# A change to a kernel

A Trainium2 kernel in raw Bass. Each change is traced through the code before it is run; then its result is given, and at the end why.

## The inputs

The reference program's inputs, by name, type and shape:

~~~text
x: float32 [64, 64, 256]
ctx_2048: float32 [64, 64, 256]
L0_xattn_Wg: float32 [32, 64]
L0_xattn_bg: float32 [32]
L0_xattn_Wtheta: float32 [32, 64]
L0_xattn_btheta: float32 [32]
L0_xattn_Wphi: float32 [32, 64]
L0_xattn_bphi: float32 [32]
L0_xattn_Wz: float32 [64, 32]
L0_xattn_bz: float32 [64]
L0_xattn_gamma: float32 [64]
L0_xattn_beta: float32 [64]
L1_xattn_ln1_w: float32 [256]
L1_xattn_ln1_b: float32 [256]
L1_xattn_ln2_w: float32 [256]
L1_xattn_ln2_b: float32 [256]
L1_xattn_maa_x: float32 [256]
L1_xattn_maa_w1: float32 [256, 160]
L1_xattn_maa_w2: float32 [5, 32, 256]
L1_xattn_maa_stack: float32 [5, 256]
L1_xattn_time_decay: float32 [256]
L1_xattn_decay_w1: float32 [256, 64]
L1_xattn_decay_w2: float32 [64, 256]
L1_xattn_faaaa: float32 [32, 8]
L1_xattn_Wr: float32 [256, 256]
L1_xattn_Wk: float32 [256, 256]
L1_xattn_Wv: float32 [256, 256]
L1_xattn_Wg: float32 [256, 256]
L1_xattn_Wo: float32 [256, 256]
L1_xattn_gn_w: float32 [256]
L1_xattn_gn_b: float32 [256]
L1_xattn_ffn_maa_k: float32 [256]
L1_xattn_ffn_maa_r: float32 [256]
L1_xattn_ffn_Wk: float32 [256, 256]
L1_xattn_ffn_Wr: float32 [256, 256]
L1_xattn_ffn_Wv: float32 [256, 256]
~~~

## The kernel

This version passes the check below. Parts that the changes do not touch are left out, as marked.

~~~python
from contextlib import ExitStack
import concourse.bass as bass
from concourse import mybir
F32 = mybir.dt.float32
ALU = mybir.AluOpType
ACT = mybir.ActivationFunctionType
AX = mybir.AxisListType
P = 128
WARM_0, WARM_1, WARM_A, WARM_B, WARM_C, WARM_D = 8, 2, 2, 2, 6, 17
B, C, T, CI = 64, 64, 256, 32
L, E, H, S = C, T, 32, 8
EPS = 1e-5
PAIRS = B // 2
QUADS = B // 4
NB = 8
CHUNKS = B // NB
TOK = NB * L
# ... lines 18 to 24 stand in the diff
WR, WK, WV, WG, WO, FK, FR, FV = range(8)
C_PROD, C_SELF, C_ONES, C_AVG, C_HALF, C_ID = 0, 8, 9, 10, 11, 12
ONES, AVG, HALF, ID = 0, 1, 2, 3
def wait(eng, sem, value):
    if isinstance(value, int) and value <= 0:
        return
    eng.wait_ge(sem, value)
# ... lines 32 to 35 left out
def keep_warm(nc, lhs, rhs, bank, count):
    for _ in range(count):
        nc.tensor.matmul(bank[:, 0:T], lhs, rhs, start=True, stop=True)
def attention(nc, sem, t, d):
# ... lines 40 to 46 stand in the diff
    s_thph, s_gzr = sem("thetaphi_ready"), sem("gz_ready")
# ... lines 48 to 57 left out
    with ctx:
        def sb(name, shape):
            return ctx.enter_context(nc.sbuf_tensor(name, shape, F32))
# ... lines 61 to 82 left out
        def _(sp):
            def load_pair(pi, p):
                sp.dma_start(x2[p][:, :], d["x"][pi, :, :]).then_inc(s_xin[p], 16)
                sp.dma_start(c2[p][:, :], d["ctx"][pi, :, :]).then_inc(s_xin[p], 16)
            load_pair(0, 0)
            for dst, src in ((wg, d["Wg"]), (wzT, d["WzT"]), (bg, d["bg"]), (bz, d["bz"]), (bth, d["bth"]),
                             (bph[2 * CI:4 * CI, :], d["bph"])):
                sp.dma_start(dst[:, :], src).then_inc(s_w, 16)
            sp.wait_ge(s_zero, 3)
            for b in range(2):
                sp.dma_start(bd_th[C * b:C * b + C, CI * b:CI * b + CI], d["WthT"]).then_inc(s_bd, 16)
# ... lines 94 to 100 stand in the diff
                    sp.dma_start(c2[p][:, :], d["ctx"][bass.ds(q * 2 + p, 1)].rearrange("a p f -> p (a f)")).then_inc(s_xin[p], 16)
            sp.dma_start(t["x_chunk"][:, :, :], d["x"][0:TILES].rearrange("a p f -> p a f")).then_inc(t["x_in"], 16)
        @block.gpsimd
# ... lines 104 to 116 stand in the diff
                pool.dma_start(t["gn_eh"][rows, :, :], d["vec"][e:P:S, GNW:GNB + 1, :]).then_inc(t["s_late"], 16)
            pool.wait_ge(t["s_late"], 16 * LATE)
# ... lines 119 to 122 left out
            s0 = t["s0"]
# ... lines 124 to 147 left out
        def _(pe):
# ... lines 149 to 201 left out
            def warm(count):
                keep_warm(nc, wyz[:, 0, 0:P], wyz[:, 0, :], ps_av[1], count)
# ... lines 204 to 213 left out
            pe.wait_ge(s_bd, 64)
            warm(WARM_1)
            pe.wait_ge(s_wcs, 3)
            pe.wait_ge(s_bd, 64)
            for n in range(-2, 5):
# ... lines 219 to 225 stand in the diff
                body(n, n % 2)
        @block.scalar
        def _(act):
            def exps(pi, p, e):
# ... lines 230 to 232 left out
                for i in range(2):
                    mm = nc.scalar.activation(pr[b][:, i, :], ps_f[e][:, T * i:T * i + T], ACT.Exp,
# ... lines 235 to 261 left out
            nc.scalar.copy(bd_gz[C:2 * C, C:2 * C], ps_gz[C:2 * C, 0:C]).then_inc(s_wcs, 1)
# ... lines 263 to 269 stand in the diff
                body(n, n % 2)
        @block.vector
        def _(dve):
# ... lines 273 to 312 left out
            nc.vector.tensor_scalar(bgb[:, :], ones[:, :], bg[:, 0:1], None, ALU.mult).then_inc(s_bgb, 1)
# ... lines 314 to 320 stand in the diff
                body(n, n % 2)
            dve.wait_ge(s_bn, PAIRS)
# ... lines 323 to 333 left out
        def warm(count):
            keep_warm(nc, t["cst"][:, ID, :], t["cst"][:, 0:2, :].rearrange("p a b -> p (a b)"), spare, count)
# ... lines 336 to 372 left out
def rwkv(nc, sem, t, d, out):
    wyz, cst, vec, wsq, low_w, xr_in = t["wyz"], t["cst"], t["vec"], t["wsq"], t["low_w"], t["x_chunk"]
# ... lines 375 to 379 left out
    st1, mv1_s, ln1_var, ln1_rstd, zn_ready = sem("ln1_stats"), sem("ln1_moments"), sem("ln1_var"), sem("ln1_rstd"), sem("zn_ready")
# ... lines 381 to 386 stand in the diff
    ruk_ready, head_sum, bonus_ready = sem("ruk_ready"), sem("head_sum_done"), sem("bonus_ready")
    kv_pool, kv_vector, col_ready, scanned, prod_ready, prod_used, att_done = sem("kv_by_pool"), sem("kv_by_vector"), sem("col_ready"), sem("scanned"), sem("prod_ready"), sem("prod_used"), sem("att_done")
    att_copied, att_sq, var_ln, gn_rstd, gn_scaled, ag_ready = sem("att_copied"), sem("att_squared"), sem("var_ln"), sem("gn_rstd"), sem("att_scaled"), sem("att_gated")
    x1_ready, st2, mv2_s, ln2_var, ln2_rstd, zn2_ready = sem("x1_ready"), sem("ln2_stats"), sem("ln2_moments"), sem("ln2_var"), sem("ln2_rstd"), sem("zn2_ready")
# ... lines 391 to 399 stand in the diff
              "dec1": (dec_tanh, 1, 1), "h0": (bonus_ready, 1, 2), "h1": (bonus_ready, 2, 2),
              "v0": (v_ready, 1, 2), "v1": (v_ready, 2, 2), "k0": (k_ready, 1, 2), "k1": (k_ready, 2, 2),
              "r0": (r_ready, 1, 2), "r1": (r_ready, 2, 2), "g0": (gate_ready, 1, 2), "g1": (gate_ready, 2, 2)}
    for j in range(5):
        A_READ[f"w{j}a"], A_READ[f"w{j}b"] = (mod_ready, 2 * j + 1, 10), (mod_ready, 2 * j + 2, 10)
    NA, NA_COUNT = len(A_ORDER), len(A_COUNT)
    C_ORDER = ["var0", "var1", "o0", "o1", "T0", "T1", "k0", "k1", "r0", "r1", "v0", "v1"]
    C_READ = {"var0": (var_ln, 1, 2), "var1": (var_ln, 2, 2), "o0": (x1_ready, 1, 2), "o1": (x1_ready, 2, 2),
# ... lines 408 to 417 stand in the diff
            return ctx.enter_context(nc.sbuf_tensor(name, shape, F32))
# ... lines 419 to 424 left out
        st1b, mv1, ve1, rs1 = sb("st1", [P, TILES, 6]), sb("mv1", [P, TILES, 2]), sb("ve1", [P, 2, TILES]), sb("rs1", [P, 2, TILES])
        st2b, mv2, ve2, rs2 = sb("st2", [P, TILES, 6]), sb("mv2", [P, TILES, 2]), sb("ve2", [P, 2, TILES]), sb("rs2", [P, 2, TILES])
        xn, xn2 = sb("xn", [P, EC * NB, L1]), sb("xn2", [P, EC * NB, L1])
# ... lines 428 to 430 left out
        t1 = sb("mix_t", [P, TOK])
        low_t = sb("low_t", [P, TOK])
        x5 = [sb(f"x5_{i}", [P, EC * NB, L]) for i in range(2)]
# ... lines 434 to 451 left out
        def bt(ap):
            return ap.rearrange("p (b t) -> p b t", t=L)
# ... lines 454 to 461 left out
        def a_at(n, name):
            body = a_body(n, name)
            if isinstance(body, int) and body in (-1, CHUNKS - 1):
                here = [x for x in A_COUNT if (x in OWN) == (body == CHUNKS - 1)]
                return (0 if body < 0 else CHUNKS * NA_COUNT - 2) + here.index(name) + 1
            return (body + 1) * NA_COUNT - 2 + A_COUNT.index(name) + 1
        def kv_at(n, h, q):
# ... lines 469 to 474 stand in the diff
        def _(sp):
            def load_x(n):
                wait(sp, z_ready, n)
                sp.dma_start(xr_in[:, :, :], d["x"][bass.ds(n * TILES, TILES)].rearrange("a p f -> p a f")).then_inc(x_in, 16)
            def spread_v(n, h):
                sp.wait_ge(v_ready, n * 2 + h + 1)
                wait(sp, prod_used, n * 4 + 2 * h - 2)
# ... lines 482 to 495 left out
            load_x(1)
# ... lines 497 to 503 stand in the diff
            store(CHUNKS - 1)
            sp.wait_ge(stored, 16 * CHUNKS + 16)
        @block.gpsimd
        def _(pool):
            def rstd(n, var_sem, sem_out, src, dst):
                pool.wait_ge(var_sem, n * 2 + 2)
                nc.gpsimd.tensor_tensor(dst[:, 0, :], src[:, 0, :], t["mhalf"][:, :], ALU.pow).then_inc(sem_out, 1)
                pool.wait_ge(sem_out, n * 2 + 1)
                nc.gpsimd.tensor_tensor(dst[:, 1, :], src[:, 1, :], dst[:, 0, :], ALU.mult).then_inc(sem_out, 1)
            def prev(n, shift_sem, sem_out, src, dst):
                wait(pool, shift_sem, n)
                for c in range(EC):
                    nc.gpsimd.tensor_copy(dst[:, NB * c:NB * c + NB, 0], src[:, c, bass.ds(n * NB, NB)]).then_inc(sem_out, 1)
            def b_kv(n, p, h, q):
                pool.wait_ge(v_spread[h], n * 16 * S + 16 * S)
                pool.wait_ge(k_ready, n * 2 + h + 1)
# ... lines 520 to 563 stand in the diff
                keep_warm(nc, ident, cst[:, 0:2, :].rearrange("p a b -> p (a b)"), att, count)
            def a_bank(n, name):
                g = A_ORDER.index(name)
                first = isinstance(n, int) and n == 0 and name not in OWN
# ... lines 568 to 571 left out
                s, i, count = A_READ[before]
# ... lines 573 to 592 left out
            def a_turn(n):
                pe.wait_ge(zn_ready, n * TILES + TILES)
                for c in range(EC):
                    turn(zn, a_bank, n, c).then_inc(a_done, 1)
            def a_mix(n):
                pe.wait_ge(xm_ready, n * 2 + 2)
                for name, lo, hi in (("m0", 0, P), ("m1", P, P + MIX)):
                    bank = a_bank(n, name)
                    for c in range(EC):
                        mm = nc.tensor.matmul(bank[0:hi - lo, :], t["w1"][:, c, lo:hi], xm[:, TOK * c:TOK * c + TOK],
                                              start=(c == 0), stop=(c == EC - 1))
                    mm.then_inc(a_done, 1)
# ... lines 605 to 632 stand in the diff
                pe.wait_ge(ruk_ready, n * 2 + h + 1)
                nc.tensor.matmul(a_bank(n, f"h{h}")[:, :], ones_head, bon[h][:, :], start=True, stop=True).then_inc(head_sum, 1)
            def b_reduce(n, h, q):
                pe.wait_ge(prod_ready, n * 4 + 2 * h + q + 1)
                if q == 0:
                    wait(pe, att_copied, n * 2 + h)
                for i in range(4):
                    mm = nc.tensor.matmul(att[32 * i:32 * i + 32, :], pick[:, q, :], vb[h][:, 2 * i + q, :],
                                          start=(q == 0), stop=False)
                mm.then_inc(prod_used, 1)
            def b_bonus(n, h):
                pe.wait_ge(bonus_ready, n * 2 + h + 1)
                nc.tensor.matmul(att[:, :], turn_eh, bon[h][:, :], start=False, stop=True).then_inc(att_done, 1)
            def c_var(n):
                for h in range(2):
                    pe.wait_ge(att_sq, n * 2 + h + 1)
                    nc.tensor.matmul(c_bank(n, f"var{h}")[:, :], avg_head, sq[h][:, :], start=True, stop=True).then_inc(c_done, 1)
# ... lines 650 to 670 left out
            def c_turn(n):
                pe.wait_ge(zn2_ready, n * TILES + TILES)
                for c in range(EC):
                    turn(zn2, c_bank, n, c).then_inc(c_done, 1)
            def c_key(n):
                pe.wait_ge(xk_ready, n * 2 + 2)
                for o in range(EC):
                    project(c_bank(n, f"k{o}"), FK, lambda c: zn2[:, TOK * c:TOK * c + TOK], o).then_inc(c_done, 1)
            def c_recept(n):
                pe.wait_ge(xr_ready, n * 2 + 2)
                rows(n, "r0", lambda c: xrr[:, c, :], FR)
                rows(n, "r1", lambda c: xrr[:, c, :], FR)
            def c_value(n):
# ... lines 684 to 757 stand in the diff
                act.wait_ge(x_in, n * 16 + 16)
                nc.scalar.activation(xr_in[:, :, :], xr_in[:, :, :], ACT.Identity, bias=t["bnb"][:, 0:1]).then_inc(x_biased, 1)
            def state_column(n, h, q):
                part = 2 * h + q
                wait(act, prod_ready, n * 4 + part - 1)
                nc.scalar.activation(st[q][:, :, :, 0], t["s0"][:, h, q:S:2, bass.ds(n * NB, NB)], ACT.Copy).then_inc(col_ready, 1)
            def normalise(n, s_rstd, rsb, dst, s_out):
# ... lines 765 to 767 left out
                for m in range(TILES):
                    nc.scalar.activation(dst[:, E * m:E * m + E], wyz[:, bass.ds(n * TILES + m, 1), :].rearrange("p a f -> p (a f)"),
                                         ACT.Identity, bias=rsb[:, 1, m:m + 1], scale=rsb[:, 0, m:m + 1]).then_inc(s_out, 1)
            def a_norm(n):
                normalise(n, ln1_rstd, rs1, zn, zn_ready)
# ... lines 773 to 779 stand in the diff
                                         bias=col(LN1B, c), scale=col(LN1W, c)).then_inc(xn_ready, 1)
            def a_tanh(n):
                act.wait_ge(a_done, a_at(n, "m0"))
                nc.scalar.activation(t1[:, :], ab("m0")[:, :], ACT.Tanh).then_inc(mix_tanh, 1)
                act.wait_ge(a_done, a_at(n, "m1"))
                nc.scalar.activation(low_t[0:MIX, :], ab("m1")[0:MIX, :], ACT.Tanh).then_inc(mix_tanh, 1)
            def a_dec(n):
                act.wait_ge(a_done, a_at(n, "dec1"))
                wait(act, dec_done, n * 2)
                nc.scalar.activation(low_t[DEC:2 * DEC, :], ab("dec1")[DEC:2 * DEC, :], ACT.Tanh).then_inc(dec_tanh, 1)
            def a_w(n, h):
# ... lines 791 to 804 left out
            def a_gate(n, p):
                for h in range(2):
                    act.wait_ge(a_done, a_at(n, f"g{h}"))
                    nc.scalar.activation(gate[p][h][:, :], ab(f"g{h}")[:, :], ACT.Silu).then_inc(gate_ready, 1)
            def b_att(n, h):
                act.wait_ge(att_done, n * 2 + h + 1)
                wait(act, gn_scaled, n * 2 + h - 1)
                nc.scalar.activation(attc[:, h, :], att[:, :], ACT.Copy).then_inc(att_copied, 1)
            def c_square(n, h):
                act.wait_ge(att_copied, n * 2 + h + 1)
                wait(act, gn_scaled, n * 2 + h - 1)
                nc.scalar.activation(sq[h][:, :], attc[:, h, :], ACT.Square).then_inc(att_sq, 1)
# ... lines 817 to 833 left out
            def c_kk(n):
# ... lines 835 to 840 left out
            def c_rr(n):
                for i in range(2):
# ... lines 843 to 905 stand in the diff
                wait_apart(nc, dve, src_sem, src_at, eps[:, 1:2])
# ... lines 907 to 914 left out
            def a_z(n):
                dve.wait_ge(x_biased, n + 1)
                z = wyz[:, bass.ds(n * TILES, TILES), :]
                nc.vector.scalar_tensor_tensor(z, z, t["bna"][:, 0:1], xr_in[:, :, :], ALU.mult, ALU.add).then_inc(z_ready, 1)
            def a_zm(n):
                moments(n, z_ready, n + 1, st1b, mv1, ve1, st1, mv1_s, ln1_var)
            def a_shift(n):
# ... lines 922 to 924 left out
                dve.wait_ge(sx_ready, n + 1)
                for c in range(EC):
                    nc.vector.scalar_tensor_tensor(bt(xm[:, TOK * c:TOK * c + TOK]), sx[:, NB * c:NB * c + NB, :], col(MAAX, c),
                                                   xn[:, NB * c:NB * c + NB, 1:L1], ALU.mult, ALU.add).then_inc(xm_ready, 1)
            def a_mod(n, j):
                wait(dve, a_done, a_at(n, X5_READ_BY[j - 2]) if j >= 2 else 0 if isinstance(n, int) and n == 0 else a_at(n - 1, X5_READ_BY[4 - j]))
                for c, name in enumerate((f"w{j}a", f"w{j}b")):
# ... lines 932 to 937 stand in the diff
                    dve.wait_ge(r_ready, n * 2 + h + 1)
                    wait(dve, att_done, n * 2 + h - 1)
                    nc.vector.scalar_tensor_tensor(bon[h][:, :], r[p][h][:, :], col(BONUS, h), k[p][h][:, :], ALU.mult, ALU.mult).then_inc(ruk_ready, 1)
            def b_bonus(n, h):
                dve.wait_ge(head_sum, n * 2 + h + 1)
                dve.wait_ge(v_ready, n * 2 + h + 1)
                nc.vector.tensor_tensor(bon[h][:, :], ab(f"h{h}")[:, :], v[h][:, :], ALU.mult).then_inc(bonus_ready, 1)
            def b_kv(n, p, h, q):
                dve.wait_ge(v_spread[h], n * 16 * S + 16 * S)
                dve.wait_ge(k_ready, n * 2 + h + 1)
# ... lines 948 to 954 stand in the diff
                if q == 0:
                    dve.wait_ge(w_ready, n * 2 + h + 1)
                dve.wait_ge(*kv_at(n, h, q))
# ... lines 958 to 966 left out
            def c_gn(n, p):
# ... lines 968 to 974 left out
            def c_x1(n):
                moments(n, x1_ready, n * 2 + 2, st2b, mv2, ve2, st2, mv2_s, ln2_var)
            def c_shift(n):
                dve.wait_ge(xn2_ready, n * 2 + 2)
                dve.wait_ge(xprev2, n * 2 + 2)
                dve.wait_ge(stored, n * 16 + 16)
                nc.vector.tensor_tensor(sx2[:, :, :], xn2[:, :, 0:L], xn2[:, :, 1:L1], ALU.subtract).then_inc(sx2_ready, 1)
                dve.wait_ge(sx2_ready, n + 1)
                for dst, v_, s_out in ((lambda c: zn2[:, TOK * c:TOK * c + TOK], FMK, xk_ready), (lambda c: xrr[:, c, :], FMR, xr_ready)):
# ... lines 984 to 990 stand in the diff
                    if i == 0:
# ... lines 992 to 1040 stand in the diff
            dve.sem_inc(y_mid, 2)
            dve.sem_inc(stored, 16)
# ... lines 1043 to 1057 stand in the diff
        def sb(name, shape):
            return ctx.enter_context(nc.sbuf_tensor(name, shape, F32))
        def sem(name):
            return ctx.enter_context(nc.semaphore(name))
        t = {
            "wyz": sb("wyz", [P, PAIRS, T]),
            "stats": sb("stats", [P, PAIRS, 6]),
            "cst": sb("cst", [P, 4, P]),
            "vec": sb("vec", [P, 16, EC]),
# ... lines 1067 to 1074 stand in the diff
            "prev0": sb("prev0", [P, EC, B]),
# ... lines 1076 to 1082 left out
            "s_late": sem("late_weights_in"),
# ... lines 1084 to 1144 left out
~~~

## The check

Each version is built for the chip and then run in the instruction-level simulator with its race detector on. The run must end, and the outputs must be finite and agree with the reference within bounds. A version can fail by a data race, a semaphore race, a deadlock, NaN or inf, wrong values, a read of memory that it has not written, or a refusal by the build. The simulator fills memory that was never written with NaN and refuses most reads of bytes that still belong to an earlier tile. The race detector takes semaphore waits and drains, with what follows from them, as order. Queue order serves between TensorE's matmuls and transposes, except in the row-tile case below; on another engine it does not order a compute instruction's write after an earlier compute instruction's read, whatever the distance. It also counts as data races, when nothing orders them, two engines on one PSUM bank and 32-partition quadrant, reads included; two matmuls from different row tiles of one tiling mode into one bank and quadrant; and two Pool instructions in which different Q7 cores both read or both write the same 16 partitions, the cores being counted from each operand's start partition. A wait on an engine's compute instruction covers its earlier compute instructions. Most reads of SBUF or PSUM bytes last written under another tensor's name are refused, padding included.

## Change 1, to the kernel above

~~~diff
--- before.py
+++ after.py
@@ -18,7 +18,7 @@
 TILES = TOK // P
 EC = E // P
 L1 = L + 1
-LATE = 29
+LATE = 32
 HH = H // 2
 MIX, DEC = 32, 64
 (LN1W, LN1B, LN2W, LN2B, MAAX, STK0, TDEC, BONUS, GNW, GNB, FMK, FMR) = (0, 1, 2, 3, 4, 5, 10, 11, 12, 13, 14, 15)
@@ -40,7 +40,7 @@
     s_xin = [sem("pair_even_in"), sem("pair_odd_in")]
     s_w, s_cst = sem("weights_in"), sem("constants_in")
     s_zero, s_blank = sem("blockdiag_zeroed"), sem("blank_ready")
-    s_bd = sem("blockdiag_in")
+    s_bd, s_pad = sem("blockdiag_in"), sem("padded_weights_zeroed")
     s_wc, s_wcs = sem("gz_weight_done"), sem("gz_weight_ready")
     s_bgb = sem("bg_spread")
     s_proj, s_gz = sem("thetaphi_done"), sem("gz_done")
@@ -94,7 +94,7 @@
                 sp.dma_start(bd_ph[C * b:C * b + C, CI * b:CI * b + CI], d["WphT"]).then_inc(s_bd, 16)
             sp.dma_start(ident, d["cst"][:, C_ID, :]).then_inc(s_cst, 16)
             load_pair(1, 1)
-            with sp.Fori(1, QUADS) as q:
+            for q in range(1, QUADS):
                 for p in range(2):
                     sp.wait_ge(s_gz, q * 2 + p - 1)
                     sp.dma_start(x2[p][:, :], d["x"][bass.ds(q * 2 + p, 1)].rearrange("a p f -> p (a f)")).then_inc(s_xin[p], 16)
@@ -104,13 +104,18 @@
         def _(pool):
             for m, value in ((ones, 1.0), (bd_th, 0.0), (bd_ph, 0.0), (bd_gz, 0.0)):
                 nc.gpsimd.memset(m[:, :], value).then_inc(s_zero, 1)
+            for m in (t["w2"], t["low_w"]):
+                nc.gpsimd.memset(m[:, :, :], 0.0).then_inc(s_pad, 1)
             pool.wait_ge(s_xin[1], 64)
             for dst, src in ((t["cst"][:, ONES:ID, :], d["cst"][:, C_ONES:C_ID, :]), (t["vec"], d["vec"]), (t["bnv"], d["bnv"]), (t["wsq"][:, 0:WO], d["wsq"][:, 0:WO]), (t["wsq"][:, FK:], d["wsq"][:, FK:]), (t["w1"], d["w1"]),
-                             (t["w2"], d["w2"][0:P, :]), (t["dw1"], d["dw1"]), (t["s0"], d["s0"]),
+                             (t["dw1"], d["dw1"]), (t["s0"], d["s0"]),
                              (t["prev1"], d["prev1"]), (t["prev0"], d["prev0"])):
                 pool.dma_start(dst[(slice(None),) * len(dst.shape)], src).then_inc(t["s_late"], 16)
-            pool.dma_start(t["low_w"][0:MIX, :], d["w2"][P:P + MIX, :]).then_inc(t["s_late"], 16)
-            pool.dma_start(t["low_w"][DEC:2 * DEC, :], d["dw2"]).then_inc(t["s_late"], 16)
+            pool.wait_ge(s_pad, 2)
+            for i in range(4):
+                pool.dma_start(t["w2"][MIX * i:MIX * i + MIX, i, :], d["w2"][MIX * i:MIX * i + MIX, :]).then_inc(t["s_late"], 16)
+            pool.dma_start(t["low_w"][0:MIX, 0, :], d["w2"][P:P + MIX, :]).then_inc(t["s_late"], 16)
+            pool.dma_start(t["low_w"][DEC:2 * DEC, 1, :], d["dw2"]).then_inc(t["s_late"], 16)
             for e in range(S):
                 rows = slice(HH * e, HH * e + HH)
                 pool.dma_start(t["wsq"][rows, WO, :, :], d["wsq"][e:P:S, WO, :, :]).then_inc(t["s_late"], 16)
@@ -219,7 +224,7 @@
                 if n == 0:
                     pe.wait_ge(s_cst, 16)
                 body(n, n % 2)
-            with pe.Fori(5, PAIRS - 3, 2) as n:
+            for n in range(5, PAIRS - 3, 2):
                 body(n, 1)
                 body(n + 1, 0)
             for n in range(PAIRS - 3, PAIRS + 1):
@@ -263,7 +268,7 @@
             nc.scalar.copy(gzb[:, :], ps_proj[:, 0:C]).then_inc(s_wcs, 1)
             for n in range(-2, 5):
                 body(n, n % 2)
-            with act.Fori(5, PAIRS - 3, 2) as n:
+            for n in range(5, PAIRS - 3, 2):
                 body(n, 1)
                 body(n + 1, 0)
             for n in range(PAIRS - 3, PAIRS + 1):
@@ -314,7 +319,7 @@
             dve.wait_ge(s_wcs, 3)
             for n in range(0, 6):
                 body(n, n % 2)
-            with dve.Fori(6, PAIRS - 2, 2) as n:
+            for n in range(6, PAIRS - 2, 2):
                 body(n, 0)
                 body(n + 1, 1)
             for n in range(PAIRS - 2, PAIRS + 2):
@@ -381,6 +386,7 @@
     xn_ready, xprev, sx_ready, xm_ready = sem("xn_ready"), sem("xprev_ready"), sem("sx_ready"), sem("xm_ready")
     mix_tanh, mod_ready, x5_ready = sem("mix_tanh"), sem("modulated"), sem("x5_ready")
     dec_tanh, dec_done, dec_exp, w_ready = sem("decay_tanh"), sem("decay_done"), sem("decay_exp"), sem("w_ready")
+    x5_dve = sem("x5_ready_by_vector")
     v_ready, k_ready, r_ready, gate_ready = sem("v_ready"), sem("k_ready"), sem("r_ready"), sem("gate_ready")
     a_done = sem("a_matmuls_done")
     v_spread = [sem("v_spread_0"), sem("v_spread_1")]
@@ -391,9 +397,9 @@
     xn2_ready, xprev2, sx2_ready, xk_ready, xr_ready = sem("xn2_ready"), sem("xprev2_ready"), sem("sx2_ready"), sem("xk_ready"), sem("xr_ready")
     relu_ready, kk_ready, rr_ready, y_mid, out_ready, stored = sem("relu_ready"), sem("kk_ready"), sem("rr_ready"), sem("y_mid"), sem("out_ready"), sem("out_stored")
     c_done = sem("c_matmuls_done")
-    init_done = sem("init_done")
-    A_ORDER = ["T0", "T1", "g0", "g1", "h0", "h1", "m0", "m1", "w0a", "w0b", "w1a", "w1b", "w2a", "w2b", "dec1",
-               "v0", "v1", "w3a", "w3b", "k0", "k1", "r0", "r1", "w4a", "w4b"]
+    init_done, low_zero = sem("init_done"), sem("low_rows_zeroed")
+    A_ORDER = ["T0", "T1", "g0", "g1", "h0", "h1", "m0", "m1", "w0a", "w0b", "w1a", "w1b", "v0", "v1", "w2a",
+               "w2b", "dec1", "w3a", "w3b", "k0", "k1", "r0", "r1", "w4a", "w4b"]
     OWN = ("g0", "g1", "h0", "h1")
     A_COUNT = [x for x in A_ORDER if x not in ("h0", "h1")]
     A_READ = {"T0": (xn_ready, 1, 2), "T1": (xn_ready, 2, 2), "m0": (mix_tanh, 1, 2), "m1": (mix_tanh, 2, 2),
@@ -408,10 +414,12 @@
               "T0": (xn2_ready, 1, 2), "T1": (xn2_ready, 2, 2), "k0": (relu_ready, 1, 2), "k1": (relu_ready, 2, 2),
               "r0": (rr_ready, 1, 2), "r1": (rr_ready, 2, 2), "v0": (y_mid, 1, 2), "v1": (y_mid, 2, 2)}
     NC = len(C_ORDER)
-    MIX_OF = [1, 2, 0, 3, 4]
+    MIX_OF = [2, 1, 0, 3, 4]
+    X5_READ_BY = ["v1", "dec1", "k1", "r1", "g1"]
+    ADD_BY_VECTOR = ()
+    ADD_BY_POOL = (0, 1, 2, 3, 4)
     KV_BY_POOL = ((0, 0), (0, 1), (1, 0))
     KV_BY_VECTOR = ((1, 1),)
-    X5_READ_BY = ["dec1", "v1", "k1", "r1", "g1"]
     ctx = ExitStack()
     with ctx:
         def sb(name, shape):
@@ -469,6 +477,10 @@
             if (h, q) in KV_BY_POOL:
                 return kv_pool, n * len(KV_BY_POOL) + KV_BY_POOL.index((h, q)) + 1
             return kv_vector, n * len(KV_BY_VECTOR) + KV_BY_VECTOR.index((h, q)) + 1
+        def x5_at(n, j):
+            if j in ADD_BY_VECTOR:
+                return x5_dve, n * len(ADD_BY_VECTOR) + ADD_BY_VECTOR.index(j) + 1
+            return x5_ready, n * len(ADD_BY_POOL) + ADD_BY_POOL.index(j) + 1
         def c_at(n, name):
             return n * NC + C_ORDER.index(name) + 1
         @block.sync
@@ -497,7 +509,7 @@
             spread_v(0, 0)
             spread_v(0, 1)
             body(0, c=False)
-            with sp.Fori(1, CHUNKS - 2) as n:
+            for n in range(1, CHUNKS - 2):
                 body(n)
             body(CHUNKS - 2, x=False)
             body(CHUNKS - 1, a=False, x=False)
@@ -520,44 +532,61 @@
                 src = vb[h][:, q:S:2, :].rearrange("p e (b t) -> p e b t", t=L)
                 wait(pool, prod_ready, n * 4 + 2 * h + q - 1)
                 nc.gpsimd.tensor_tensor(st[q][:, :, :, 1:L], src[:, :, :, 0:L - 1], wide(k[p][h][:, :])[:, :, :, 0:L - 1],
-                                        ALU.mult).then_inc(kv_pool, 1)
+                                        ALU.mult).then_inc(kv_at(n, h, q)[0], 1)
             def add_x(n, j):
                 pool.wait_ge(mod_ready, n * 10 + 2 * j + 2)
                 nc.gpsimd.tensor_tensor(x5[j % 2][:, :, :], x5[j % 2][:, :, :], xn[:, :, 1:L1], ALU.add).then_inc(x5_ready, 1)
-            def body(n, p, a=True, b=True, c=True, z=True):
-                q = 1 - p
-                if a:
-                    prev(n + 1, sx_ready, xprev, t["prev1"], xn)
-                if c:
-                    prev(n - 1, sx2_ready, xprev2, t["prev0"], xn2)
-                if b:
-                    b_kv(n, p, 0, 1)
-                if a:
-                    add_x(n + 1, 0)
-                if b:
-                    b_kv(n, p, 1, 0)
-                if a:
-                    add_x(n + 1, 1)
-                if c:
-                    rstd(n - 1, ln2_var, ln2_rstd, ve2, rs2)
-                if a:
-                    add_x(n + 1, 2)
-                    add_x(n + 1, 3)
+            def fill_pass(n, p):
+                q = 1 - p
+                prev(n + 1, sx_ready, xprev, t["prev1"], xn)
+                rstd(n + 2, ln1_var, ln1_rstd, ve1, rs1)
+            def first_pass(n, p):
+                q = 1 - p
+                prev(n + 1, sx_ready, xprev, t["prev1"], xn)
+                b_kv(n, p, 0, 1)
+                add_x(n + 1, 0)
+                b_kv(n, p, 1, 0)
+                add_x(n + 1, 1)
+                add_x(n + 1, 2)
+                add_x(n + 1, 3)
+                rstd(n + 2, ln1_var, ln1_rstd, ve1, rs1)
+                b_kv(n + 1, q, 0, 0)
+                add_x(n + 1, 4)
+            def body(n, p, z=True):
+                q = 1 - p
+                prev(n + 1, sx_ready, xprev, t["prev1"], xn)
+                prev(n - 1, sx2_ready, xprev2, t["prev0"], xn2)
+                b_kv(n, p, 0, 1)
+                add_x(n + 1, 0)
+                b_kv(n, p, 1, 0)
+                add_x(n + 1, 1)
+                rstd(n - 1, ln2_var, ln2_rstd, ve2, rs2)
+                add_x(n + 1, 2)
+                add_x(n + 1, 3)
                 if z:
                     rstd(n + 2, ln1_var, ln1_rstd, ve1, rs1)
-                if a:
-                    b_kv(n + 1, q, 0, 0)
-                    add_x(n + 1, 4)
+                b_kv(n + 1, q, 0, 0)
+                add_x(n + 1, 4)
+            def last_pass(n, p):
+                q = 1 - p
+                prev(n - 1, sx2_ready, xprev2, t["prev0"], xn2)
+                b_kv(n, p, 0, 1)
+                b_kv(n, p, 1, 0)
+                rstd(n - 1, ln2_var, ln2_rstd, ve2, rs2)
+            def drain_pass(n, p):
+                q = 1 - p
+                prev(n - 1, sx2_ready, xprev2, t["prev0"], xn2)
+                rstd(n - 1, ln2_var, ln2_rstd, ve2, rs2)
             rstd(0, ln1_var, ln1_rstd, ve1, rs1)
-            body(-1, 1, b=False, c=False)
-            body(0, 0, c=False)
-            with pool.Fori(1, CHUNKS - 4, 2) as n:
+            fill_pass(-1, 1)
+            first_pass(0, 0)
+            for n in range(1, CHUNKS - 4, 2):
                 body(n, 1)
                 body(n + 1, 0)
             body(CHUNKS - 3, 1)
             body(CHUNKS - 2, 0, z=False)
-            body(CHUNKS - 1, 1, a=False, z=False)
-            body(CHUNKS, 0, a=False, b=False, z=False)
+            last_pass(CHUNKS - 1, 1)
+            drain_pass(CHUNKS, 0)
         @block.tensor
         def _(pe):
             def warm(count):
@@ -605,28 +634,32 @@
             def a_mod(n, j):
                 i = MIX_OF[j]
                 pe.wait_ge(mix_tanh, n * 2 + (2 if i == 4 else 1))
+                if i == 4:
+                    pe.wait_ge(dec_tanh, n + 1)
                 for c, name in enumerate((f"w{j}a", f"w{j}b")):
                     bank = a_bank(n, name)
                     if i < 4:
-                        lhs, rhs = t["w2"][MIX * i:MIX * i + MIX, P * c:P * c + P], t1[MIX * i:MIX * i + MIX, :]
+                        lhs, rhs = t["w2"][:, i, P * c:P * c + P], t1[:, :]
                     else:
-                        lhs, rhs = low_w[0:MIX, P * c:P * c + P], low_t[0:MIX, :]
+                        lhs, rhs = low_w[:, 0, P * c:P * c + P], low_t[:, :]
                     nc.tensor.matmul(bank[:, :], lhs, rhs, start=True, stop=True).then_inc(a_done, 1)
             def x5_half(j):
                 return lambda c: x5[j % 2][:, NB * c:NB * c + NB, :].rearrange("p b t -> p (b t)")
             def a_dec1(n):
-                pe.wait_ge(x5_ready, n * 5 + 1)
+                pe.wait_ge(*x5_at(n, 1))
                 bank = a_bank(n, "dec1")
                 for c in range(EC):
-                    mm = nc.tensor.matmul(bank[DEC:2 * DEC, :], t["dw1"][:, c, :], x5_half(0)(c), start=(c == 0), stop=(c == EC - 1))
+                    mm = nc.tensor.matmul(bank[DEC:2 * DEC, :], t["dw1"][:, c, :], x5_half(1)(c), start=(c == 0), stop=(c == EC - 1))
                 mm.then_inc(a_done, 1)
             def a_dec2(n, h):
                 pe.wait_ge(dec_tanh, n + 1)
+                if isinstance(n, int) and n == 0:
+                    pe.wait_ge(low_zero, 1)
                 wait(pe, scanned, (n - 1) * 16 + 8 * h + 8)
-                nc.tensor.matmul(bt(w[h][:, :])[:, :, 1:L], low_w[DEC:2 * DEC, P * h:P * h + P],
-                                 bt(low_t[DEC:2 * DEC, :])[:, :, 0:L - 1], start=True, stop=True).then_inc(dec_done, 1)
+                nc.tensor.matmul(bt(w[h][:, :])[:, :, 1:L], low_w[:, 1, P * h:P * h + P],
+                                 bt(low_t[:, :])[:, :, 0:L - 1], start=True, stop=True).then_inc(dec_done, 1)
             def a_proj(n, j, letter, weight):
-                pe.wait_ge(x5_ready, n * 5 + j + 1)
+                pe.wait_ge(*x5_at(n, j))
                 for o in range(EC):
                     project(a_bank(n, f"{letter}{o}"), weight, x5_half(j), o).then_inc(a_done, 1)
             def b_head_sum(n, h):
@@ -684,74 +717,108 @@
                 pe.wait_ge(kk_ready, n * 2 + 2)
                 rows(n, "v0", lambda c: kk[:, c, :], FV)
                 rows(n, "v1", lambda c: kk[:, c, :], FV)
-            def fill(n, where, count):
-                if isinstance(n, int) and n == where:
-                    if n == CHUNKS:
-                        pe.wait_ge(att_copied, CHUNKS * 2)
-                    warm(count)
-            def body(n, a=True, b=True, c=True):
-                if a:
-                    a_turn(n + 1)
-                    fill(n, -1, 9)
-                if b:
-                    a_proj(n, 4, "g", WG)
-                if c:
-                    c_var(n - 1)
-                    fill(n, CHUNKS, 12)
-                if b:
-                    b_head_sum(n, 0)
-                    b_head_sum(n, 1)
-                if a:
-                    a_mix(n + 1)
-                    a_mod(n + 1, 0)
-                    fill(n, -1, 2)
-                if c:
-                    c_out(n - 1)
-                    fill(n, CHUNKS, 11)
-                if a:
-                    a_mod(n + 1, 1)
-                    fill(n, -1, 1)
-                if b:
-                    b_reduce(n, 0, 0)
-                if a:
-                    a_mod(n + 1, 2)
-                    a_dec1(n + 1)
-                    fill(n, -1, 2)
-                if b:
-                    b_reduce(n, 0, 1)
-                    b_bonus(n, 0)
-                if a:
-                    a_dec2(n + 1, 0)
-                    a_proj(n + 1, 1, "v", WV)
-                if c:
-                    c_turn(n - 1)
-                    fill(n, CHUNKS, 8)
-                if a:
-                    a_mod(n + 1, 3)
-                if c:
-                    c_key(n - 1)
-                    c_recept(n - 1)
-                    c_value(n - 1)
-                if a:
-                    a_proj(n + 1, 2, "k", WK)
-                if b:
-                    b_reduce(n, 1, 0)
-                if a:
-                    a_proj(n + 1, 3, "r", WR)
-                    a_mod(n + 1, 4)
-                if b:
-                    b_reduce(n, 1, 1)
-                    b_bonus(n, 1)
-                if a:
-                    a_dec2(n + 1, 1)
+            def fill_pass(n):
+                a_turn(n + 1)
+                warm(9)
+                a_mix(n + 1)
+                a_mod(n + 1, 0)
+                a_mod(n + 1, 1)
+                a_proj(n + 1, 0, "v", WV)
+                a_mod(n + 1, 2)
+                a_dec1(n + 1)
+                a_dec2(n + 1, 0)
+                a_mod(n + 1, 3)
+                a_proj(n + 1, 2, "k", WK)
+                a_proj(n + 1, 3, "r", WR)
+                a_mod(n + 1, 4)
+                a_dec2(n + 1, 1)
+            def first_pass(n):
+                a_turn(n + 1)
+                a_proj(n, 4, "g", WG)
+                b_head_sum(n, 0)
+                b_head_sum(n, 1)
+                a_mix(n + 1)
+                a_mod(n + 1, 0)
+                a_mod(n + 1, 1)
+                b_reduce(n, 0, 0)
+                a_proj(n + 1, 0, "v", WV)
+                a_mod(n + 1, 2)
+                a_dec1(n + 1)
+                b_reduce(n, 0, 1)
+                b_bonus(n, 0)
+                a_dec2(n + 1, 0)
+                a_mod(n + 1, 3)
+                a_proj(n + 1, 2, "k", WK)
+                b_reduce(n, 1, 0)
+                a_proj(n + 1, 3, "r", WR)
+                a_mod(n + 1, 4)
+                b_reduce(n, 1, 1)
+                b_bonus(n, 1)
+                a_dec2(n + 1, 1)
+            def body(n):
+                a_turn(n + 1)
+                a_proj(n, 4, "g", WG)
+                c_var(n - 1)
+                b_head_sum(n, 0)
+                b_head_sum(n, 1)
+                a_mix(n + 1)
+                a_mod(n + 1, 0)
+                c_out(n - 1)
+                a_mod(n + 1, 1)
+                b_reduce(n, 0, 0)
+                a_proj(n + 1, 0, "v", WV)
+                a_mod(n + 1, 2)
+                a_dec1(n + 1)
+                b_reduce(n, 0, 1)
+                b_bonus(n, 0)
+                a_dec2(n + 1, 0)
+                c_turn(n - 1)
+                a_mod(n + 1, 3)
+                c_key(n - 1)
+                c_recept(n - 1)
+                c_value(n - 1)
+                a_proj(n + 1, 2, "k", WK)
+                b_reduce(n, 1, 0)
+                a_proj(n + 1, 3, "r", WR)
+                a_mod(n + 1, 4)
+                b_reduce(n, 1, 1)
+                b_bonus(n, 1)
+                a_dec2(n + 1, 1)
+            def last_pass(n):
+                a_proj(n, 4, "g", WG)
+                c_var(n - 1)
+                b_head_sum(n, 0)
+                b_head_sum(n, 1)
+                c_out(n - 1)
+                b_reduce(n, 0, 0)
+                b_reduce(n, 0, 1)
+                b_bonus(n, 0)
+                c_turn(n - 1)
+                c_key(n - 1)
+                c_recept(n - 1)
+                c_value(n - 1)
+                b_reduce(n, 1, 0)
+                b_reduce(n, 1, 1)
+                b_bonus(n, 1)
+            def drain_pass(n):
+                c_var(n - 1)
+                warm(24)
+                c_out(n - 1)
+                warm(22)
+                c_turn(n - 1)
+                warm(16)
+                c_key(n - 1)
+                c_recept(n - 1)
+                c_value(n - 1)
             warm(WARM_D)
-            body(-1, b=False, c=False)
-            body(0, c=False)
-            with pe.Fori(1, CHUNKS - 2, 2) as n:
+            fill_pass(-1)
+            first_pass(0)
+            for n in range(1, CHUNKS - 2, 2):
                 body(n)
                 body(n + 1)
-            body(CHUNKS - 1, a=False)
-            body(CHUNKS, a=False, b=False)
+            last_pass(CHUNKS - 1)
+            pe.wait_ge(att_copied, CHUNKS * 2)
+            drain_pass(CHUNKS)
         @block.scalar
         def _(act):
             def a_bias(n):
@@ -773,7 +840,7 @@
             def c_norm(n):
                 normalise(n, ln2_rstd, rs2, zn2, zn2_ready)
             def a_xn(n):
-                wait(act, x5_ready, n * 5)
+                wait(act, *x5_at(n - 1, ADD_BY_POOL[-1]))
                 for c in range(EC):
                     act.wait_ge(a_done, a_at(n, f"T{c}"))
                     nc.scalar.activation(xn[:, NB * c:NB * c + NB, 1:L1], bt(ab(f"T{c}")[:, :]), ACT.Identity,
@@ -843,63 +910,105 @@
                     act.wait_ge(c_done, c_at(n, f"r{i}"))
                     nc.scalar.activation(rr[:, 2 * i:2 * i + 2, :], cb(f"r{i}")[:, :].rearrange("p (m f) -> p m f", m=2),
                                          ACT.Tanh, scale=0.5).then_inc(rr_ready, 1)
-            def body(n, p, a=True, b=True, c=True, z=True):
-                q = 1 - p
-                if a:
-                    a_xn(n + 1)
-                if b:
-                    a_gate(n, p)
-                if c:
-                    c_rstd(n - 1)
-                if b:
-                    state_column(n, 0, 1)
-                    a_w(n, 1)
-                if a:
-                    a_tanh(n + 1)
+            def fill_pass(n, p):
+                q = 1 - p
+                a_xn(n + 1)
+                a_tanh(n + 1)
+                a_bias(n + 2)
+                a_copy(n + 1, "v", v, v_ready)
+                a_dec(n + 1)
+                a_w(n + 1, 0)
+                state_column(n + 1, 0, 0)
+                a_copy(n + 1, "k", k[q], k_ready)
+                a_norm(n + 2)
+                a_copy(n + 1, "r", r[q], r_ready)
+                state_column(n + 1, 0, 1)
+            def first_pass(n, p):
+                q = 1 - p
+                a_xn(n + 1)
+                a_gate(n, p)
+                a_w(n, 1)
+                a_tanh(n + 1)
+                a_bias(n + 2)
+                a_copy(n + 1, "v", v, v_ready)
+                a_dec(n + 1)
+                state_column(n, 1, 0)
+                b_att(n, 0)
+                a_w(n + 1, 0)
+                c_square(n, 0)
+                state_column(n, 1, 1)
+                a_norm(n + 2)
+                a_copy(n + 1, "k", k[q], k_ready)
+                state_column(n + 1, 0, 0)
+                a_copy(n + 1, "r", r[q], r_ready)
+                b_att(n, 1)
+                c_square(n, 1)
+            def body(n, p, z=True):
+                q = 1 - p
+                a_xn(n + 1)
+                a_gate(n, p)
+                c_rstd(n - 1)
+                state_column(n, 0, 1)
+                a_w(n, 1)
+                a_tanh(n + 1)
                 if z:
                     a_bias(n + 2)
-                if c:
-                    c_x1(n - 1)
-                if a:
-                    a_dec(n + 1)
-                if b:
-                    state_column(n, 1, 0)
-                if c:
-                    c_norm(n - 1)
-                if b:
-                    b_att(n, 0)
-                if a:
-                    a_w(n + 1, 0)
-                    a_copy(n + 1, "v", v, v_ready)
-                if c:
-                    c_xn2(n - 1)
-                    c_kk(n - 1)
-                if b:
-                    c_square(n, 0)
-                    state_column(n, 1, 1)
-                if c:
-                    c_rr(n - 1)
+                c_x1(n - 1)
+                a_copy(n + 1, "v", v, v_ready)
+                a_dec(n + 1)
+                state_column(n, 1, 0)
+                c_norm(n - 1)
+                b_att(n, 0)
+                a_w(n + 1, 0)
+                c_xn2(n - 1)
+                c_kk(n - 1)
+                c_square(n, 0)
+                state_column(n, 1, 1)
+                c_rr(n - 1)
                 if z:
                     a_norm(n + 2)
-                if a:
-                    a_copy(n + 1, "k", k[q], k_ready)
-                    state_column(n + 1, 0, 0)
-                    a_copy(n + 1, "r", r[q], r_ready)
-                if b:
-                    b_att(n, 1)
-                    c_square(n, 1)
+                a_copy(n + 1, "k", k[q], k_ready)
+                state_column(n + 1, 0, 0)
+                a_copy(n + 1, "r", r[q], r_ready)
+                b_att(n, 1)
+                c_square(n, 1)
+            def last_pass(n, p):
+                q = 1 - p
+                a_gate(n, p)
+                c_rstd(n - 1)
+                state_column(n, 0, 1)
+                a_w(n, 1)
+                c_x1(n - 1)
+                state_column(n, 1, 0)
+                state_column(n, 1, 1)
+                c_norm(n - 1)
+                b_att(n, 0)
+                c_xn2(n - 1)
+                c_kk(n - 1)
+                c_square(n, 0)
+                c_rr(n - 1)
+                b_att(n, 1)
+                c_square(n, 1)
+            def drain_pass(n, p):
+                q = 1 - p
+                c_rstd(n - 1)
+                c_x1(n - 1)
+                c_norm(n - 1)
+                c_xn2(n - 1)
+                c_kk(n - 1)
+                c_rr(n - 1)
             act.wait_ge(init_done, 3)
             a_bias(0)
             a_norm(0)
-            body(-1, 1, b=False, c=False)
-            body(0, 0, c=False)
-            with act.Fori(1, CHUNKS - 4, 2) as n:
+            fill_pass(-1, 1)
+            first_pass(0, 0)
+            for n in range(1, CHUNKS - 4, 2):
                 body(n, 1)
                 body(n + 1, 0)
             body(CHUNKS - 3, 1)
             body(CHUNKS - 2, 0, z=False)
-            body(CHUNKS - 1, 1, a=False, z=False)
-            body(CHUNKS, 0, a=False, b=False, z=False)
+            last_pass(CHUNKS - 1, 1)
+            drain_pass(CHUNKS, 0)
         @block.vector
         def _(dve):
             def moments(n, src_sem, src_at, stb, mvb, veb, s_st, s_mv, s_var):
@@ -932,6 +1041,9 @@
                     dve.wait_ge(a_done, a_at(n, name))
                     nc.vector.scalar_tensor_tensor(x5[j % 2][:, NB * c:NB * c + NB, :], bt(ab(name)[:, :]), col(STK0 + MIX_OF[j], c),
                                                    sx[:, NB * c:NB * c + NB, :], ALU.add, ALU.mult).then_inc(mod_ready, 1)
+                if j in ADD_BY_VECTOR or (isinstance(n, int) and n == 0):
+                    dve.wait_ge(mod_ready, n * 10 + 2 * j + 2)
+                    nc.vector.tensor_tensor(x5[j % 2][:, :, :], x5[j % 2][:, :, :], xn[:, :, 1:L1], ALU.add).then_inc(x5_at(n, j)[0], 1)
             def b_ruk(n, p):
                 for h in range(2):
                     dve.wait_ge(k_ready, n * 2 + h + 1)
@@ -948,7 +1060,7 @@
                 src = vb[h][:, q:S:2, :].rearrange("p e (b t) -> p e b t", t=L)
                 wait(dve, prod_ready, n * 4 + 2 * h + q - 1)
                 nc.vector.tensor_tensor(st[q][:, :, :, 1:L], src[:, :, :, 0:L - 1], wide(k[p][h][:, :])[:, :, :, 0:L - 1],
-                                        ALU.mult).then_inc(kv_vector, 1)
+                                        ALU.mult).then_inc(kv_at(n, h, q)[0], 1)
             def b_scan(n, p, h, q):
                 part = 2 * h + q
                 src = vb[h][:, q:S:2, :].rearrange("p e (b t) -> p e b t", t=L)
@@ -984,7 +1096,7 @@
                     for c in range(EC):
                         nc.vector.scalar_tensor_tensor(bt(dst(c)), sx2[:, NB * c:NB * c + NB, :], col(v_, c),
                                                        xn2[:, NB * c:NB * c + NB, 1:L1], ALU.mult, ALU.add).then_inc(s_out, 1)
-            def c_final(n):
+            def c_gate_value(n):
                 for i in range(2):
                     dve.wait_ge(rr_ready, n * 2 + i + 1)
                     dve.wait_ge(c_done, c_at(n, f"v{i}"))
@@ -992,49 +1104,87 @@
                         dve.wait_ge(xr_ready, n * 2 + 2)
                     nc.vector.scalar_tensor_tensor(y[:, 2 * i:2 * i + 2, :], rr[:, 2 * i:2 * i + 2, :], 1.0,
                                                    cb(f"v{i}")[:, :].rearrange("p (m f) -> p m f", m=2), ALU.add, ALU.mult).then_inc(y_mid, 1)
+            def c_final(n):
                 for i in range(2):
                     dve.wait_ge(y_mid, n * 2 + i + 3)
                     nc.vector.scalar_tensor_tensor(y[:, 2 * i:2 * i + 2, :], y[:, 2 * i:2 * i + 2, :], 0.5,
                                                    wyz[:, bass.ds(n * TILES + 2 * i, 2), :], ALU.mult, ALU.add).then_inc(out_ready, 1)
-            def body(n, p, a=True, b=True, c=True, z=True):
-                q = 1 - p
-                if b:
-                    b_scan(n, p, 0, 0)
-                    b_ruk(n, p)
-                if a:
-                    a_shift(n + 1)
-                if b:
-                    b_bonus(n, 0)
-                    b_bonus(n, 1)
-                if c:
-                    c_gn(n - 1, q)
-                if a:
-                    a_mod(n + 1, 0)
-                if b:
-                    b_scan(n, p, 0, 1)
-                if a:
-                    a_mod(n + 1, 1)
-                if c:
-                    c_x1(n - 1)
-                if a:
-                    a_mod(n + 1, 2)
-                if b:
-                    b_scan(n, p, 1, 0)
-                if c:
-                    c_shift(n - 1)
+            def fill_pass(n, p):
+                q = 1 - p
+                a_shift(n + 1)
+                a_mod(n + 1, 0)
+                a_mod(n + 1, 1)
+                a_mod(n + 1, 2)
+                a_mod(n + 1, 3)
+                a_z(n + 2)
+                a_zm(n + 2)
+                b_kv(n + 1, q, 0, 0)
+                b_scan(n + 1, q, 0, 0)
+                a_mod(n + 1, 4)
+            def first_pass(n, p):
+                q = 1 - p
+                b_ruk(n, p)
+                a_shift(n + 1)
+                b_bonus(n, 0)
+                b_bonus(n, 1)
+                a_mod(n + 1, 0)
+                b_scan(n, p, 0, 1)
+                a_mod(n + 1, 1)
+                a_mod(n + 1, 2)
+                b_scan(n, p, 1, 0)
+                a_mod(n + 1, 3)
+                a_z(n + 2)
+                a_zm(n + 2)
+                b_kv(n, p, 1, 1)
+                b_scan(n, p, 1, 1)
+                a_mod(n + 1, 4)
+            def body(n, p, z=True):
+                q = 1 - p
+                b_scan(n, p, 0, 0)
+                b_ruk(n, p)
+                a_shift(n + 1)
+                b_bonus(n, 0)
+                b_bonus(n, 1)
+                c_gn(n - 1, q)
+                a_mod(n + 1, 0)
+                b_scan(n, p, 0, 1)
+                a_mod(n + 1, 1)
+                c_x1(n - 1)
+                a_mod(n + 1, 2)
+                b_scan(n, p, 1, 0)
+                c_shift(n - 1)
+                a_mod(n + 1, 3)
                 if z:
                     a_z(n + 2)
-                if a:
-                    a_mod(n + 1, 3)
                 if z:
                     a_zm(n + 2)
-                if b:
-                    b_kv(n, p, 1, 1)
-                    b_scan(n, p, 1, 1)
-                if c:
-                    c_final(n - 1)
-                if a:
-                    a_mod(n + 1, 4)
+                b_kv(n, p, 1, 1)
+                b_scan(n, p, 1, 1)
+                c_gate_value(n - 1)
+                c_final(n - 1)
+                a_mod(n + 1, 4)
+            def last_pass(n, p):
+                q = 1 - p
+                b_scan(n, p, 0, 0)
+                b_ruk(n, p)
+                b_bonus(n, 0)
+                b_bonus(n, 1)
+                c_gn(n - 1, q)
+                b_scan(n, p, 0, 1)
+                c_x1(n - 1)
+                b_scan(n, p, 1, 0)
+                c_shift(n - 1)
+                b_kv(n, p, 1, 1)
+                b_scan(n, p, 1, 1)
+                c_gate_value(n - 1)
+                c_final(n - 1)
+            def drain_pass(n, p):
+                q = 1 - p
+                c_gn(n - 1, q)
+                c_x1(n - 1)
+                c_shift(n - 1)
+                c_gate_value(n - 1)
+                c_final(n - 1)
             nc.vector.memset(eps[:, 0:1], EPS).then_inc(init_done, 1)
             for h in range(2):
                 nc.vector.memset(bt(w[h][:, :])[:, :, 0], 0.0).then_inc(init_done, 1)
@@ -1043,15 +1193,16 @@
             dve.wait_ge(init_done, 3)
             a_z(0)
             a_zm(0)
-            body(-1, 1, b=False, c=False)
-            body(0, 0, c=False)
-            with dve.Fori(1, CHUNKS - 4, 2) as n:
+            nc.vector.memset(low_t[MIX:DEC, :], 0.0).then_inc(low_zero, 1)
+            fill_pass(-1, 1)
+            first_pass(0, 0)
+            for n in range(1, CHUNKS - 4, 2):
                 body(n, 1)
                 body(n + 1, 0)
             body(CHUNKS - 3, 1)
             body(CHUNKS - 2, 0, z=False)
-            body(CHUNKS - 1, 1, a=False, z=False)
-            body(CHUNKS, 0, a=False, b=False, z=False)
+            last_pass(CHUNKS - 1, 1)
+            drain_pass(CHUNKS, 0)
 def program(nc, d, out):
     ctx = ExitStack()
     with ctx:
@@ -1067,8 +1218,8 @@
             "bnv": sb("bnv", [P, 2]),
             "wsq": sb("wsq", [P, 8, EC, E]),
             "w1": sb("w1", [P, EC, 5 * MIX]),
-            "w2": sb("w2", [P, E]),
-            "low_w": sb("low_w", [P, E]),
+            "w2": sb("w2", [P, 4, E]),
+            "low_w": sb("low_w", [P, 2, E]),
             "dw1": sb("dw1", [P, EC, DEC]),
             "s0": sb("s0", [P, 2, S, B]),
             "prev1": sb("prev1", [P, EC, B]),
~~~

### Trace

1. Hunks in order.
- `LATE` becomes 32; `s_pad` is new; `w2` becomes [P,4,E] and `low_w` [P,2,E], zeroed by Pool before the DMAs that fill blocks of them.
- Every `Fori` becomes a Python `range`.
- New semaphores `x5_dve` and `low_zero`; `A_ORDER`, `MIX_OF` and `X5_READ_BY` reordered; `x5_at` added; `b_kv` increments `kv_at(n, h, q)[0]`.
- Each engine's `body` is split into `fill_pass`, `first_pass`, `body`, `last_pass`, `drain_pass`. The fill pass moves the x5 additions and the first k·v product from Pool to Vector.
- PE low-rank matmuls read all 128 rows; warm counts change; the `att_copied` wait moves before `drain_pass`.
- Vector clears `low_t[MIX:DEC]`.

2. `LATE`. The list now holds cst, vec, bnv, two wsq, w1, dw1, s0, prev1, prev0: 10. Adding 4 for `w2`, 2 for `low_w` and 8·2 in the `e` loop gives 32. It matches `pool.wait_ge(t["s_late"], 16 * LATE)`.

3. Could a memset land over a weight? `pool.wait_ge(s_pad, 2)` stands before the six block DMAs, and both memsets increment `s_pad`. Destination `t["w2"][MIX*i:MIX*i+MIX, i, :]` is [32,256], as is its source. Growth is 3 KiB + 1 KiB per partition; many buffers are unprinted, so no total can be formed.

4. Ranges. CHUNKS = 8, so `range(1, 4, 2)` gives bodies 1 to 4, followed by 5, 6, last 7, drain 8. PE's `range(1, 6, 2)` gives 1 to 6. PAIRS = 32: PE and ACT cover 5 to 28, Vector 6 to 29. These agree with the old trips. `a_at` special-cases integer bodies -1 and 7 only, which the loops never produce.

5. Full-height reads of `low_t`. Are rows 0:32, 32:64 and 64:128 all written? ACT writes m1's tanh into rows 0:32 and then dec1's into 64:128, so `pe.wait_ge(dec_tanh, n + 1)` covers both. Rows 32:64 are Vector's memset; `a_dec2(0, ·)` waits `low_zero`, and `a_mod(0, 4)` is issued later on PE. The zero weight rows meet finite values. `a_mod(·, i<4)` reads `t1`, wholly written by m0's tanh, and `w2[:, i]`, zero outside its block.

6. Can ACT overwrite `low_t[0:MIX]` while `a_dec2(n, 1)` still reads it? ACT waits for `a_done` at m1 of n+1, a matmul issued after `a_dec2(n, 1)`. The Trainium skill's TensorE page says matmuls complete in program order, so the old read has ended. Rows 64:128 are rewritten only after `dec_done` n·2.

7. `a_done` numbering. PE's new order is T, g, m, w0, w1, v, w2, dec1, w3, k, r, w4, and `A_ORDER` lists the same with h uncounted. Fill contributes 21 and each body 23, in agreement with `(body + 1) * NA_COUNT - 2`. `X5_READ_BY` j=0 is v1 and j=1 dec1, as `a_proj(·, 0, "v")` and `x5_half(1)` use them. `MIX_OF` swaps columns 2 and 1 accordingly. The bank-selection lines are left out.

8. x5 in the fill. For n = 0 Vector adds and increments `x5_ready` to 1…5. Pool's first increment, `add_x(1, 0)`, waits `mod_ready` 12. Vector issues that increment after `a_mod(0, 4)`'s add, so the wait covers all five. No two producers are open at once here.

9. Now the same construction for `kv_pool`. Vector's fill runs `b_kv(0, 0, 0, 0)`; `(0,0)` is in `KV_BY_POOL`, so `kv_at(0,0,0)` is `(kv_pool, 1)` and Vector increments `kv_pool`. Next, `b_scan(0, 0, 0, 0)` executes `dve.wait_ge(*kv_at(n, h, q))`, that is `kv_pool` ≥ 1.

Pool's first increment of `kv_pool` is `b_kv(0, 0, 0, 1)` in `first_pass(0, 0)`. Is it held behind Vector's product? The waits on Pool's way there, beside those of `rstd(0)` and Pool's waits on its own `ln1_rstd`, are:
- `rstd(1)`: `ln1_var` ≥ 4, from `a_zm(1)`, which precedes Vector's `b_kv`;
- `prev(1)`: `sx_ready` ≥ 1, from `a_shift(0)`, earlier still;
- `v_spread[0]` ≥ 128 and `k_ready` ≥ 1, from SP and ACT; Vector's own `b_kv` waits for the same two;
- `prod_ready` ≥ 0·4 + 0 + 1 - 1 = 0, which `wait` drops.

None of these follows Vector's increment.

10. Consequence by hand. `kv_pool` = 0; `v_spread[0]` reaches 128 and `k_ready` 1. Vector starts the `st[0]` product while Pool starts the `st[1]` product. If Pool's increment arrives first, `kv_pool` = 1 comes from `st[1]`, and the wait of `b_scan(0, 0, 0, 0)` is met although `st[0]` is still being written. Could Vector's queue order excuse that? The Trainium skill's VectorE page states that a same-engine read after write needs a semaphore, and this is the semaphore that was meant to supply it.

In the old text Pool made both products, `b_kv(0, …, 0, 0)` in `body(-1)` first, so one engine's sequence fed the semaphore.

11. Does another wait of that scan close it? `w_ready` ≥ 1 comes from ACT's `a_w(0, 0)`, and `state_column(0, 0, 0)` precedes the k copy. Neither depends on Vector's product. Later values cause no similar trouble: value 2 needs both increments, and Pool's second product waits `prod_ready` ≥ 1.

12. Deadlock in the fill. PE's v needs `x5_ready` 1 from Vector; Vector's `a_mod(0, 2)` needs v1; dec1 needs `x5_ready` 2; k and r need 3 and 4, all before Vector blocks on `k_ready`. ACT's `a_norm(1)` stands between the k and r copies and needs Pool's `rstd(1)`, fed by `a_zm(1)`. This chain ends.

13. Steady body: ACT copies v before the dec tanh, as PE produces them; `state_column(n, 1, 0)` needs only `prod_ready` n·4+1. In the last pass `state_column(7, 1, 1)` needs `b_scan(7, 0, 1)`, which Vector reaches after `c_gn(6)`, whose inputs ACT supplied earlier. No cycle appears in the printed lines. The moved `att_copied` ≥ 16 is supplied by ACT's `b_att(7, 1)`.

14. Weighing. The block weights, x5 hand-over and orders hold. The `kv_pool` ≥ 1 wait can be met by Vector's or by Pool's increment, with nothing ordering the two, on every schedule a detector considers. The exposed `st[0]` read is the same fault seen as data, and the semaphore is met first. Forecast: a semaphore race around the first scan.

Verdict before the run: it fails with a semaphore race (chance of passing: 12 in 100).

### Result

The version failed with a semaphore race.

~~~text
SemaphoreRace: DVE (I-5458) waits for semaphore $166 kv_by_pool >= 1, which can be met by DVE (I-5455) (incremented it to 1) and also by Pool (I-2836) (incremented it to 2): on hardware the wait may pass after either.
~~~

## Trying a fix

Steps 9 and 10 found this: I-5458 is the `kv_by_pool` wait of `b_scan(0, 0, 0, 0)`, I-5455 Vector's fill product, I-2836 Pool's `b_kv(0, 0, 0, 1)`. Pool's increment must follow Vector's, and a wait before that product supplies this. Step 8 already clears `x5_ready`.

~~~diff
--- before.py
+++ after.py
@@ -544,4 +544,5 @@
                 q = 1 - p
                 prev(n + 1, sx_ready, xprev, t["prev1"], xn)
+                pool.wait_ge(kv_pool, 1)
                 b_kv(n, p, 0, 1)
                 add_x(n + 1, 0)
~~~

Only Vector's fill product can meet Pool's new wait, since Pool's own increments come after it. So every uncounted increment is ordered behind the one that `b_scan(0, 0, 0, 0)` counts, and the totals stay 1, 2, 3, 4. Pool has already issued `prev(0)`, `prev(1)` and both early `rstd` calls, which Vector and ACT need, so no cycle appears. What remains is a second fault in the bank selection or other left-out lines. Chance of passing: 83 in 100.

The patched version passed the check.

The run confirms that the race on `kv_by_pool` is gone and that no second fault stops this check; the patched version was not run on a chip. The patch cures the fault. It gives up the overlap of the first `st[0]` product on Vector with the first `st[1]` product on Pool. Giving Vector's fill product a semaphore of its own, with the counts in `kv_at` shifted, would be another place to mend; it was not run.

## Why change 1 failed

The deciding rule is the message's: increments with no order between them must not each be able to meet one wait. An increment that the wait did not count is safe once it is ordered after the wait, or after the increments that were counted. Before the change, Pool's own sequence gave that order, since it made both products.

A chip can be harmed too. If Pool finishes first, the scan may read `st[0]` before Vector's product has landed, and the Trainium skill's VectorE page says the pipeline drain does not make a same-engine read after write safe. The scan's own lines are left out, and corruption on a chip was not tested.

The trace in hindsight. The forecast was right. Steps 9 and 10 decided it and hold: the first listed the waits on Pool's way to its first `kv_pool` increment, the second gave the early pass.

Step 1 is too wide in saying that each engine's `body` is split: Pool, PE, ACT and Vector split theirs, while SP keeps its one `body` with flags. This does not touch the verdict.

Step 11 (the source of `w_ready`) and step 13 (the inputs of `c_gn`) rest partly on left-out lines, and step 7 says so of bank selection. The failing run leaves the rest of the order open. The patched version keeps the padded weights, the x5 hand-over, the pass split and the v-before-dec1 order of steps 7 and 12, so these pass the check there together, though no run tested any of them alone.

To carry over. When a change lets a second engine increment a semaphore, take each wait on it and list what orders the increments that the wait does not count. Where each increment adds 1, as here, one that is ordered neither after the wait nor after the counted increments can meet the wait in their place.
